# A change to a kernel

A Trainium2 kernel in raw Bass. Each change is traced through the code before it is run; then its result is given, and at the end why.

## The inputs

From the reference program:

~~~python
kernel_name = 'mk_conv_preact_d2_conv_nchw512_6dc32e'
_drawn_inputs = setup_inputs
def setup_inputs(seed: int = 0):
    np.random.seed(seed)
    _w = jnp.asarray
    def _rec_inputs():
        import jax
        import jax.numpy as jnp
        _gk = jax.random.key(seed)
        x = -9.26e-05 + 0.9999 * jax.random.normal(jax.random.fold_in(_gk, 1), (32, 512, 48, 48), jnp.float32)
        return x
    x = _rec_inputs()
    def _L0_conv_setup():
        import jax, jax.numpy as jnp
        import numpy as np
        K = 3
        M = 4
        key = jax.random.key(seed)
        ks = jax.random.split(key, 10)
        N, C, H, W = (32, 512, 48, 48)
        Cm = C // M
        P = 512
        sc = 0.05
        x = jax.random.normal(ks[0], (N, C, H, W), jnp.float32)
        Wc = jax.random.normal(ks[1], (Cm, C), jnp.float32) * sc
        bc = jax.random.normal(ks[2], (Cm,), jnp.float32) * sc
        Wkk = jax.random.normal(ks[3], (K * K,), jnp.float32) * sc
        bkk = jax.random.normal(ks[4], (K * K,), jnp.float32) * sc
        Wck = jax.random.normal(ks[5], (Cm, 2), jnp.float32) * sc
        bck = jax.random.normal(ks[6], (Cm,), jnp.float32) * sc
        b_ad = jax.random.normal(ks[7], (Cm,), jnp.float32) * sc
        Wf = jax.random.normal(ks[8], (P, Cm), jnp.float32) * sc
        bf = jax.random.normal(ks[9], (P,), jnp.float32) * sc
        return {'x': x, 'Wc': Wc, 'bc': bc, 'Wkk': Wkk, 'bkk': bkk, 'Wck': Wck, 'bck': bck, 'b_ad': b_ad, 'Wf': Wf, 'bf': bf}
    _L0_conv_all = _L0_conv_setup()
    _L0_conv_in = {k: v for k, v in _L0_conv_all.items() if k in ('Wc', 'bc', 'Wkk', 'bkk', 'Wck', 'bck', 'b_ad', 'Wf', 'bf', )}
    del _L0_conv_all
    def _L1_conv_setup():
        import jax, jax.numpy as jnp
        import numpy as np
        key = jax.random.key(seed)
        k1, k2 = jax.random.split(key)
        B, Cin, Cout, K, H, W = (32, 16, 16, 3, 256, 256)
        x = jax.random.normal(k1, (1, B * Cin, H, W), dtype=jnp.float32)
        kernels = jax.random.normal(k2, (B * Cout, Cin, K, K), dtype=jnp.float32)
        return {'x': x, 'kernels': kernels, 'batch_size': B}
    _L1_conv_all = _L1_conv_setup()
    _L1_conv_in = {k: v for k, v in _L1_conv_all.items() if k in ('kernels', )}
    del _L1_conv_all
    return {
        "x": x,
        "L0_conv_Wc": _L0_conv_in["Wc"],
        "L0_conv_bc": _L0_conv_in["bc"],
        "L0_conv_Wkk": _L0_conv_in["Wkk"],
        "L0_conv_bkk": _L0_conv_in["bkk"],
        "L0_conv_Wck": _L0_conv_in["Wck"],
        "L0_conv_bck": _L0_conv_in["bck"],
        "L0_conv_b_ad": _L0_conv_in["b_ad"],
        "L0_conv_Wf": _L0_conv_in["Wf"],
        "L0_conv_bf": _L0_conv_in["bf"],
        "L1_conv_kernels": _L1_conv_in["kernels"],
    }
def setup_inputs(seed=0):
    import zlib
    import numpy as np
    out = dict(_drawn_inputs(seed))
    spreads = {}
    factors = {'L0_conv_bc': 8.0,
     'L0_conv_Wkk': 64.0,
     'L0_conv_bkk': 27.782,
     'L0_conv_b_ad': 44.279,
     'L0_conv_bf': 24.515}
    for name, (base, spread) in spreads.items():
        noise = np.random.default_rng([zlib.crc32(name.encode()), seed]).standard_normal(out[name].shape)
        drawn = base * np.exp(spread * noise) if base else spread * noise
        out[name] = jnp.asarray(drawn.astype(out[name].dtype))
    for name, factor in factors.items():
        out[name] = (out[name] * factor).astype(out[name].dtype)
    return out
~~~

## The kernel

This version passes the check below.

~~~python
from contextlib import ExitStack
import concourse.bass as bass
from concourse import mybir
F32 = mybir.dt.float32
F32R = mybir.dt.float32r
F16 = mybir.dt.float16
ALU = mybir.AluOpType
ACT = mybir.ActivationFunctionType
AX = mybir.AxisListType
P = 128
N, C, H, W = 32, 512, 48, 48
Q = C // P
PX = H * W
CM = 128
TAPS = 9
GC = 16
GQ = P // GC
G = C // GC
OR_ = 6
IR = OR_ + 2
NB = H // OR_
M6 = OR_ * GC
BW = NB * W
ROW = 512
AT = 64
TILES = [(0, 10), (10, 10), (20, 10), (30, 10), (40, 8)]
NT = len(TILES)
MAXW = 480
EPS = 1e-5
XSCALE = 256.0
WSCALE = 8192.0
XS_RING, HL_RING, U_RING = 5, 4, 2
C_BANKS = 3
X_SLOTS = 6
X1_SLOTS = 2
T_SLOT = [0, 1, 2, 0]
UNITS = NT * Q
CUNITS = Q * OR_
PAIRS = G // 2
PER_CHUNK = PAIRS // Q
EARLY = {3: (0, 1), 4: (2, 3)}
EARLY_GROUPS = 4
AHEAD = XS_RING
C_ROUNDS = 6
C_PER_ROUND = CUNITS // C_ROUNDS
CELL = 16
BANDS = H // CELL
BAND = CELL * W
HALF = BAND // 2
STATS_IN_B = (2, 3)
STATS_LATE = (0, 1)
SQUARE_AFTER = {7: 0, 10: 1, 13: 2, 16: 3}
ROOT_AFTER = 24
SECOND_ROOT_AT = 0
SPREAD_AFTER = 0
DYN_LOW_AT = 1
SCALES_BEFORE = 2
MOMENTS_AT = {3: (0, 0), 4: (0, 1), 6: (1, 0), 7: (1, 1)}
MAXIMA_AT = {5: 0, 8: 1}
X1_SUMS_AT = 6
X1_MEANS_AT = 8
PREP_MEANS_AT = 8
PREP_VARIANCES_AT = 10
PREP_SCALED_AT = 12
def x_slot(c, odd):
    return c if c < 2 else c + 2 * odd
def partition_of(p):
    return GC * {0: 6, 7: 7}.get(p, p - 1)
CONSTS = 13
K_PARTS = 3
T_DMAS = 3
def build(nc, x, wct, bc, wkk, bkk, wck, bck, b_ad, wft, bf, kt, out):
    x_d = x.rearrange("n (q p) h w -> n q p (h w)", q=Q)
    scratch = nc.dram_tensor("x1_rows", (N, Q, OR_, P, ROW), F32, kind="Internal").ap()
    sc_w = scratch.rearrange("n q k p m -> n q p k m")
    sc_m = scratch.rearrange("n q k p m -> n k p q m")
    sc_k = scratch.rearrange("n q k (c j) m -> n q (k c) j m", j=GQ)
    with ExitStack() as ctx:
        def sb(name, shape, dt=F32):
            return ctx.enter_context(nc.sbuf_tensor(name, shape, dt))
        def bank(name):
            return ctx.enter_context(nc.psum_tensor(name, [P, 512], F32))
        def sem(name):
            return ctx.enter_context(nc.semaphore(name))
        xb = sb("xb", [P, X_SLOTS, PX])
        x1b = sb("x1b", [P, X1_SLOTS, OR_, BW])
        mrow = sb("mrow", [P, Q, W])
        tb = sb("tb", [P, 3, GQ, NB, W])
        fh = sb("fh", [P, H + 2, W + 2], F32R)
        fl = sb("fl", [P, H + 2, W + 2], F32R)
        k_h = sb("k_h", [P, G, 3, M6], F16)
        k_l = sb("k_l", [P, G, 3, M6], F16)
        xs = sb("xs", [P, 2, XS_RING * MAXW], F32R)
        hl = sb("hl", [P, HL_RING, 2, NB, W + 2], F16)
        un = sb("un", [P, U_RING, NB, W])
        dynh = sb("dynh", [P, TAPS, CM], F32R)
        dynl = sb("dynl", [P, TAPS, CM], F32R)
        dtmp = sb("dtmp", [P, TAPS, CM])
        wc = sb("wc", [P, Q, CM])
        wch = sb("wch", [P, Q, CM], F32R)
        wcl = sb("wcl", [P, Q, CM], F32R)
        wfh = sb("wfh", [P, C], F32R)
        wfl = sb("wfl", [P, C], F32R)
        rows = sb("rows", [P, 3, CM])
        ind = sb("ind", [P, GC, GQ])
        ones = sb("ones", [P, P])
        bmat = sb("bmat", [P, CM], F32R)
        onesr = sb("onesr", [P, W], F32R)
        ind8 = sb("ind8", [P, GQ])
        bcc = sb("bcc", [P, 1])
        badc = sb("badc", [P, 1])
        bfc = sb("bfc", [P, Q])
        kk9 = sb("kk9", [P, 2, TAPS])
        eps = sb("eps", [P, 2])
        kout = sb("kout", [P, 4])
        bst = sb("bst", [P, Q, 2 * BANDS, 6])
        mv = sb("mv", [P, Q, 2])
        cent = sb("cent", [P, Q, TAPS + 1])
        mx = sb("mx", [P, Q, TAPS])
        negm = sb("negm", [P, Q])
        va = sb("va", [P, 6, Q])
        ggs = sb("ggs", [P, TAPS + 1])
        gk = sb("gk", [P, TAPS])
        sums = sb("sums", [P, Q, OR_])
        nmean = sb("nmean", [P, Q])
        cen = sb("cen", [P, Q])
        m2 = sb("m2", [P, Q])
        vb = sb("vb", [P, 5, Q])
        spread = sb("spread", [P, 2, Q, GQ])
        vt = sb("vt", [P, 5, G])
        s_t = sb("s_t", [P, G])
        b_t = sb("b_t", [P, G])
        pac = [bank(f"pac{i}") for i in range(C_BANKS)]
        pb = ctx.enter_context(nc.psum_tensor("pb", [P, 2, 512], F32))
        pd = ctx.enter_context(nc.psum_tensor("pd", [P, 2, 512], F32))
        ps = bank("ps")
        const_in = sem("const_in")
        kt_in = sem("kt_in")
        pool_const = sem("pool_const")
        group_const = sem("group_const")
        bands_zero = sem("bands_zero")
        k_scaled = sem("k_scaled")
        k_hi = sem("k_hi")
        k_lo = sem("k_lo")
        kmax_all = sem("kmax_all")
        kmax_part = sem("kmax_part")
        vec_const = sem("vec_const")
        dve_const = sem("dve_const")
        behind_out = sem("behind_out")
        ahead_out = sem("ahead_out")
        dve_prep = sem("dve_prep")
        dve_dyn = sem("dve_dyn")
        dve_stat = sem("dve_stat")
        bn_done = sem("bn_done")
        max_done = sem("max_done")
        stat_ready = sem("stat_ready")
        cent_done = sem("cent_done")
        dyn_sum = sem("dyn_sum")
        dyn_hi = sem("dyn_hi")
        stat_mm = sem("stat_mm")
        stat_mm2 = sem("stat_mm2")
        stat_ready2 = sem("stat_ready2")
        sd_done = sem("sd_done")
        sd2_done = sem("sd2_done")
        negm_done = sem("negm_done")
        wc_done = sem("wc_done")
        dyn_done = sem("dyn_done")
        st_done = sem("st_done")
        mrow_done = sem("mrow_done")
        nmean_done = sem("nmean_done")
        xs_hi = sem("xs_hi")
        xs_lo = sem("xs_lo")
        a_mm = sem("a_mm")
        f_hi = sem("f_hi")
        f_lo = sem("f_lo")
        b_mm = sem("b_mm")
        y_hi = sem("y_hi")
        y_lo = sem("y_lo")
        c_mm = sem("c_mm")
        x1_done = sem("x1_done")
        cen_done = sem("cen_done")
        sq_done = sem("sq_done")
        var_done = sem("var_done")
        u_done = sem("u_done")
        hl_hi = sem("hl_hi")
        hl_lo = sem("hl_lo")
        d_mm = sem("d_mm")
        out_done = sem("out_done")
        x_in = [sem(f"x_in{c}") for c in range(Q)]
        x1_out = [sem(f"x1_out{c}") for c in range(Q)]
        t_in = [sem(f"t_in{c}") for c in range(Q)]
        stored = [sem(f"stored{c}") for c in range(Q)]
        def f32(ap):
            return ap.bitcast(F32)
        wcs = dtmp[:, 0:Q, :]
        stage = tb[:, :, :, :, :].rearrange("p a j b w -> p (a j b w)").rearrange("p (g m) -> p g m", m=M6)
        stage_flat = tb[:, :, :, :, :].rearrange("p a j b w -> p (a j b w)")
        kh_flat = k_h[:, :, :, :].rearrange("p g t m -> p (g t m)")
        kl_flat = k_l[:, :, :, :].rearrange("p g t m -> p (g t m)")
        kt_once = un[:, :, :, :].rearrange("p a b w -> p (a b w)")[:, 0:kt.shape[0] * kt.shape[1] * kt.shape[2] // P]
        kt_flat = kt.rearrange("c g m -> (c g m)").rearrange("(p m) -> p m", p=P)
        def kernel_part(i):
            m = GQ * BW
            b = (2, 0, 1)[i]
            return stage_flat[:, b * m:(b + 1) * m], kh_flat[:, b * m:(b + 1) * m], kl_flat[:, b * m:(b + 1) * m]
        def t_slot(c):
            return tb[:, T_SLOT[c], :, :, :]
        def xs_at(half, i, m):
            lo = i % XS_RING * MAXW
            return xs[:, half, lo:lo + m]
        def y_rows(half, k):
            return xs[:, half, 0:PX].rearrange("p (b k w) -> p k b w", k=OR_, w=W)[:, k]
        def pair_banks(p):
            return pb if p % 2 else pd
        def reached(eng, semaphore, value):
            if not isinstance(value, int) or value > 0:
                eng.wait_ge(semaphore, value)
        def images(eng, step):
            step(0, 0, d=False)
            step(1, 1)
            with nc.Fori(2, N - 2, 2, engines=[eng.engine], hint_back_edge=True) as n:
                step(n, 0)
                step(n + 1, 1)
            step(N - 2, 0)
            step(N - 1, 1, more=False)
        block = ctx.enter_context(nc.Block())
        @block.sync
        def _(sp):
            def load_x(n, odd, c):
                if isinstance(n, int) and n == 1 and c in STATS_IN_B:
                    sp.wait_ge(max_done, Q)
                elif c in STATS_IN_B:
                    reached(sp, x1_done, (n - 2) * CUNITS + (c + 1) * OR_)
                sp.dma_start(xb[:, x_slot(c, odd), :], x_d[n, c]).then_inc(x_in[c], 16)
            def write_x1(n, c):
                dst, made = sc_w[n, c, :, :, AT:AT + BW], n * CUNITS + (c + 1) * OR_
                sp.wait_ge(x1_done, made)
                sp.dma_start(dst, x1b[:, c % X1_SLOTS]).then_inc(x1_out[c], 16)
            def write_means(n):
                behind, ahead = sc_m[n, 0, :, :, AT + BW:AT + BW + W], sc_m[n, OR_ - 1, :, :, AT - W:AT]
                sp.wait_ge(mrow_done, n + 1)
                sp.dma_start(behind, mrow[:, :, :]).then_inc(behind_out, 16)
                sp.dma_start(ahead, mrow[:, :, :]).then_inc(ahead_out, 16)
            def load_t(n, c):
                written, free = (n + 1) * 16, n * 16
                above, below = partition_of(0), partition_of(IR - 1)
                dst = t_slot(c).rearrange("p j b w -> p j (b w)")
                whole = sc_k[n, c, :, :, AT:AT + BW]
                over = sc_k[n, c, M6 - GC:M6, :, AT - W:AT - W + BW]
                under = sc_k[n, c, 0:GC, :, AT + W:AT + W + BW]
                sp.wait_ge(x1_out[c], written)
                if c == 0:
                    sp.wait_ge(behind_out, written)
                    sp.wait_ge(ahead_out, written)
                if T_SLOT[c] in T_SLOT[:c]:
                    sp.wait_ge(stored[T_SLOT.index(T_SLOT[c])], written)
                else:
                    reached(sp, stored[Q - 1 - T_SLOT[::-1].index(T_SLOT[c])], free)
                sp.dma_start(dst[0:M6], whole).then_inc(t_in[c], 16)
                sp.dma_start(dst[above:above + GC], over).then_inc(t_in[c], 16)
                sp.dma_start(dst[below:below + GC], under).then_inc(t_in[c], 16)
            def store(n, c):
                dst, made = out[n, c], n * PAIRS + (c + 1) * PER_CHUNK
                sp.wait_ge(out_done, made)
                sp.dma_start(dst, t_slot(c)[0:M6].rearrange("p j b w -> p (j b w)")).then_inc(stored[c], 16)
            def step(n, odd, d=True, more=True):
                if d:
                    if isinstance(n, int) and n == 1:
                        sp.wait_ge(k_lo, K_PARTS)
                    for c in range(Q - 1):
                        load_t(n - 1, c)
                if more:
                    for c in STATS_IN_B:
                        load_x(n + 1, 1 - odd, c)
                for c in range(2):
                    write_x1(n, c)
                    if more and c in STATS_LATE:
                        load_x(n + 1, 1 - odd, c)
                if d:
                    store(n - 1, 0)
                write_x1(n, 2)
                if d:
                    load_t(n - 1, Q - 1)
                write_x1(n, 3)
                if d:
                    store(n - 1, 1)
                write_means(n)
                if d:
                    store(n - 1, 2)
                    store(n - 1, 3)
            for c in range(Q):
                sp.dma_start(xb[:, x_slot(c, 0), :], x_d[0, c]).then_inc(x_in[c], 16)
            for dst, src in ((wc[:, :, :], wct), (dtmp[:, 0:4, :].rearrange("p a b -> p (a b)"), wft),
                             (rows[:, 0, :], wck[0].partition_broadcast(P)), (rows[:, 1, :], wck[1].partition_broadcast(P)),
                             (rows[:, 2, :], bck.partition_broadcast(P)), (kk9[:, 0, :], wkk.partition_broadcast(P)),
                             (kk9[:, 1, :], bkk.partition_broadcast(P)), (bcc[:, :], bc.rearrange("(p a) -> p a", a=1)),
                             (badc[:, :], b_ad.rearrange("(p a) -> p a", a=1)), (bfc[:, :], bf),
                             (dtmp[0:1, Q, :], bc.rearrange("(a p) -> a p", a=1)),
                             (dtmp[32:33, Q, :], bc.rearrange("(a p) -> a p", a=1)), (kt_once, kt_flat)):
                sp.dma_start(dst, src).then_inc(const_in, 16)
            sp.wait_ge(bands_zero, 1)
            for p in range(IR):
                lo, hi = max(0, p - 2), min(OR_ - 1, p)
                k, at = partition_of(p), 2 - p + lo
                sp.dma_start(stage[k:k + GC, :, lo * GC:(hi + 1) * GC],
                             kt[:, :, at * GC:(at + hi - lo + 1) * GC]).then_inc(kt_in, 16)
            images(sp, step)
            for c in range(Q - 1):
                load_t(N - 1, c)
            store(N - 1, 0)
            load_t(N - 1, Q - 1)
            for c in range(1, Q):
                store(N - 1, c)
            for c in range(Q):
                sp.wait_ge(stored[c], N * 16)
        @block.gpsimd
        def _(pool):
            pool.memset(stage, 0.0).then_inc(bands_zero, 1)
            pool.memset(ind[:, :, :], 1.0).then_inc(pool_const, 1)
            for n, sign in enumerate((1, -1)):
                pool.wait_ge(pool_const, n + 1)
                pool.affine_select(out=ind[:, :, :], in_=ind[:, :, :], compare_op=ALU.is_ge, fill=0.0, base=0,
                                   pattern=[[-sign * GQ, GC], [-sign, GQ]], channel_multiplier=sign).then_inc(pool_const, 1)
            pool.wait_ge(kmax_part, 1)
            pool.partition_all_reduce(kout[:, 1:2], kout[:, 0:1], P, bass.bass_isa.ReduceOp.max).then_inc(kmax_all, 1)
            for i in range(K_PARTS):
                pool.wait_ge(k_hi, i + 1)
                scaled, high, low = kernel_part(i)
                pool.tensor_tensor(low, scaled, high, ALU.subtract).then_inc(k_lo, 1)
            def d_groups(n, groups):
                for g in groups:
                    pool.wait_ge(hl_hi, n * G + g + 1)
                    pool.tensor_tensor(hl[:, g % HL_RING, 1, :, 1:W + 1], un[:, g % U_RING], hl[:, g % HL_RING, 0, :, 1:W + 1],
                                       ALU.subtract).then_inc(hl_lo, 1)
            def step(n, odd, d=True, more=True):
                if d:
                    d_groups(n - 1, range(G))
            images(pool, step)
            d_groups(N - 1, range(G))
        @block.scalar
        def _(act):
            def d_groups(n, groups):
                for g in groups:
                    if g % GQ == 0:
                        act.wait_ge(t_in[g // GQ], (n + 1) * 16 * T_DMAS)
                    if g == 0:
                        act.wait_ge(st_done, n + 1)
                    reached(act, hl_lo, n * G + g - U_RING + 1)
                    act.activation(un[:, g % U_RING], t_slot(g // GQ)[:, g % GQ], ACT.Identity,
                                   bias=b_t[:, g:g + 1], scale=s_t[:, g:g + 1]).then_inc(u_done, 1)
                    act.wait_ge(u_done, n * G + g + 1)
                    reached(act, d_mm, n * G + g - HL_RING + 1)
                    act.activation(hl[:, g % HL_RING, 0, :, 1:W + 1], un[:, g % U_RING], ACT.Copy).then_inc(hl_hi, 1)
            def x_high(n, odd, i):
                t, c = divmod(i, Q)
                r0, nr = TILES[t]
                if i == 0:
                    act.wait_ge(negm_done, n + 1)
                    reached(act, c_mm, n * CUNITS)
                if i >= XS_RING:
                    act.wait_ge(a_mm, n * UNITS + i - XS_RING + 1)
                act.activation(xs_at(0, i, nr * W), xb[:, x_slot(c, odd), r0 * W:(r0 + nr) * W], ACT.Identity,
                               bias=negm[:, c:c + 1]).then_inc(xs_hi, 1)
            def f_high(n, t):
                r0, nr = TILES[t]
                act.wait_ge(a_mm, n * UNITS + Q * (t + 1))
                act.activation(fh[:, r0 + 1:r0 + 1 + nr, 1:W + 1], pac[t % 2][:, 0:nr * W].rearrange("p (r w) -> p r w", w=W),
                               ACT.Relu).then_inc(f_hi, 1)
            def y_high(n, t):
                nr = TILES[t][1]
                act.wait_ge(b_mm, n * NT + t + 1)
                act.activation(xs_at(0, t, nr * W), pb[:, t % 2, 0:nr * W], ACT.Identity, bias=badc[:, 0:1]).then_inc(y_hi, 1)
            def square(n, c):
                act.wait_ge(x1_done, n * CUNITS + (c + 1) * OR_)
                if c == 0:
                    reached(act, var_done, n)
                act.activation(cen[:, c:c + 1], sums[:, c, 0:1], ACT.Copy, scale=-1.0 / BW).then_inc(cen_done, 1)
                act.wait_ge(cen_done, n * Q + c + 1)
                reached(act, sq_done, n * Q + c)
                act.activation(fl[:, 1:H + 1, 1:W + 1], x1b[:, c % X1_SLOTS].rearrange("p k (b w) -> p (k b) w", w=W), ACT.Square,
                               bias=cen[:, c:c + 1], accum_out=m2[:, c:c + 1]).then_inc(sq_done, 1)
            def root_first(n):
                act.wait_ge(stat_mm, 3 * n + 2)
                act.activation(va[:, 3, :], ps[:, 8:8 + Q], ACT.Sqrt, bias=eps[:, 0:1]).then_inc(sd_done, 1)
            def root_second(n):
                act.wait_ge(stat_mm2, 2 * n + 2)
                act.activation(vt[:, 0, :], ps[:, 96:96 + G], ACT.Sqrt, bias=eps[:, 1:2],
                               scale=XSCALE ** -2).then_inc(sd2_done, 1)
            def dyn_high(n):
                act.wait_ge(dyn_sum, 2 * (n + 1))
                act.activation(dynh[:, :, :], dtmp[:, :, :], ACT.Relu).then_inc(dyn_hi, 1)
            def kernels(i):
                if i == 0:
                    act.wait_ge(kt_in, IR * 16)
                    act.wait_ge(vec_const, 2)
                scaled, high, _ = kernel_part(i)
                act.activation(scaled, scaled, ACT.Copy, scale=kout[:, 0:1]).then_inc(k_scaled, 1)
                act.wait_ge(k_scaled, i + 1)
                act.activation(high, scaled, ACT.Copy).then_inc(k_hi, 1)
            def step(n, odd, d=True, more=True):
                for t in range(NT):
                    for i in range(t * Q, (t + 1) * Q):
                        if i >= AHEAD:
                            x_high(n, odd, i)
                    if t:
                        f_high(n, t - 1)
                f_high(n, NT - 1)
                for t in range(NT):
                    if t in EARLY and d:
                        d_groups(n - 1, EARLY[t])
                    y_high(n, t)
                    if t == SECOND_ROOT_AT and d:
                        root_second(n - 1)
                    if not d and t < K_PARTS:
                        kernels(t)
                for g in range(EARLY_GROUPS, G):
                    if d:
                        d_groups(n - 1, [g])
                    if g in SQUARE_AFTER:
                        square(n, SQUARE_AFTER[g])
                    if g == ROOT_AFTER and more:
                        root_first(n + 1)
                if more:
                    for i in range(AHEAD):
                        x_high(n + 1, 1 - odd, i)
                    dyn_high(n + 1)
            act.wait_ge(vec_const, 1)
            root_first(0)
            for i in range(AHEAD):
                x_high(0, 0, i)
            dyn_high(0)
            images(act, step)
            root_second(N - 1)
            d_groups(N - 1, range(G))
        @block.vector
        def _(vec):
            def chain(semaphore, n, per_image):
                count = [0]
                def go(ins):
                    count[0] += 1
                    assert count[0] <= per_image
                    ins.then_inc(semaphore, 1)
                    vec.wait_ge(semaphore, n * per_image + count[0])
                return go
            go_const = chain(dve_const, 0, 5)
            def memsets():
                vec.memset(f32(fh[:, :, :]), 0.0)
                vec.memset(f32(fl[:, :, :]), 0.0)
                vec.memset(hl[:, :, :, :, :], 0.0)
                vec.memset(f32(onesr[:, :]), 1.0)
                vec.memset(ones[:, :], 1.0 / GC)
                vec.memset(f32(bmat[:, :]), 0.0)
                vec.memset(eps[:, 0:1], EPS)
                vec.memset(eps[:, 1:2], EPS / XSCALE ** 2).then_inc(vec_const, 1)
            def groups():
                vec.wait_ge(pool_const, 3)
                vec.tensor_reduce(ind8[:, :], ind[:, :, :].rearrange("p c j -> p j c"), AX.X, ALU.add).then_inc(group_const, 1)
                vec.wait_ge(group_const, 1)
                vec.tensor_scalar(ind[:, :, :], ind8[:, :].unsqueeze(1).to_broadcast([P, GC, GQ]), 1.0 / GC, None,
                                  ALU.mult).then_inc(group_const, 1)
            def kernel_maximum():
                vec.wait_ge(const_in, CONSTS * 16)
                vec.tensor_reduce(kout[:, 0:1], kt_once, AX.X, ALU.max, apply_absolute_value=True).then_inc(kmax_part, 1)
            def constants():
                vec.wait_ge(vec_const, 1)
                wf32 = dtmp[:, 0:4, :].rearrange("p a b -> p (a b)")
                vec.tensor_copy(bmat[0:1, :], dtmp[0:1, Q, :])
                vec.tensor_copy(bmat[32:33, :], dtmp[32:33, Q, :])
                go_const(vec.tensor_copy(wfh[:, :], wf32))
                vec.tensor_tensor(wfl[:, :], wf32, f32(wfh[:, :]), ALU.subtract)
                go_const(vec.tensor_tensor(dtmp[32:33, Q + 1, :], dtmp[32:33, Q, :], f32(bmat[32:33, :]), ALU.subtract))
                go_const(vec.tensor_copy(bmat[32:33, :], dtmp[32:33, Q + 1, :]))
                vec.wait_ge(kmax_all, 1)
                go_const(vec.tensor_scalar(kout[:, 3:4], kout[:, 1:2], 1e-30, 1.0 / WSCALE, ALU.max, ALU.mult))
                go_const(vec.reciprocal(kout[:, 0:1], kout[:, 3:4]))
                vec.tensor_scalar(kout[:, 2:3], kout[:, 3:4], 1.0 / XSCALE, None, ALU.mult).then_inc(vec_const, 1)
            def inverse_root(out_, sd, half_v, go):
                go(vec.reciprocal(out_, sd))
                go(vec.tensor_tensor(sd, out_, out_, ALU.mult))
                go(vec.tensor_tensor(sd, sd, half_v, ALU.mult))
                return vec.scalar_tensor_tensor(out=out_, in0=sd, scalar=1.5, in1=out_, op0=ALU.add, op1=ALU.mult)
            def moments(n, odd, c, parts=range(2 * BANDS)):
                vec.wait_ge(x_in[c], (n + 1) * 16)
                for i in parts:
                    ins = vec.bn_stats(bst[:, c, i, :], xb[:, x_slot(c, odd), i * HALF:(i + 1) * HALF])
                if parts[-1] == 2 * BANDS - 1:
                    ins.then_inc(bn_done, 1)
            def maxima(n, odd, c):
                for band in range(BANDS):
                    src = xb[:, x_slot(c, odd), band * BAND:(band + 1) * BAND]
                    ins = vec.tensor_reduce(mx[:, c, 3 * band:3 * band + 3], src.rearrange("p (r l w) -> p l r w", r=CELL, l=3),
                                            AX.XY, ALU.max)
                ins.then_inc(max_done, 1)
            PREP_LINKS = 8
            def prep_means(n):
                vec.wait_ge(max_done, Q * (n + 1))
                vec.wait_ge(bn_done, Q * (n + 1))
                vec.tensor_copy(cent[:, :, 0:TAPS], mx[:, :, :])
                for c in range(Q):
                    ins = vec.bn_aggr(mv[:, c, :], bst[:, c].rearrange("p t s -> p (t s)"))
                ins.then_inc(stat_ready, 1)
            def prep_variances(n):
                vec.wait_ge(stat_mm, 3 * n + 1)
                vec.tensor_scalar(negm[:, :], ps[:, 0:Q], -1.0, None, ALU.mult).then_inc(negm_done, 1)
                vec.wait_ge(negm_done, n + 1)
                vec.tensor_tensor(va[:, 0, :], mv[:, :, 0], negm[:, :], ALU.add).then_inc(dve_prep, 1)
                vec.wait_ge(dve_prep, PREP_LINKS * n + 1)
                vec.tensor_tensor(va[:, 1, :], va[:, 0, :], va[:, 0, :], ALU.mult).then_inc(dve_prep, 1)
                vec.wait_ge(dve_prep, PREP_LINKS * n + 2)
                vec.tensor_tensor(va[:, 2, :], va[:, 1, :], mv[:, :, 1], ALU.add).then_inc(stat_ready, 1)
                for c in range(Q):
                    vec.tensor_scalar(cent[:, c, 0:TAPS], cent[:, c, 0:TAPS], negm[:, c:c + 1], None, ALU.add)
                vec.tensor_copy(cent[:, :, TAPS], va[:, 0, :]).then_inc(cent_done, 1)
            def prep_scaled(n, step):
                if step == 0:
                    at = [2]
                    def go(ins):
                        at[0] += 1
                        ins.then_inc(dve_prep, 1)
                        vec.wait_ge(dve_prep, PREP_LINKS * n + at[0])
                    vec.wait_ge(sd_done, n + 1)
                    go(vec.tensor_scalar(va[:, 4, :], ps[:, 8:8 + Q], EPS, -0.5, ALU.add, ALU.mult))
                    inverse_root(va[:, 5, :], va[:, 3, :], va[:, 4, :], go).then_inc(dve_prep, 1)
                    assert at[0] == 6
                elif step == 1:
                    vec.wait_ge(dve_prep, PREP_LINKS * n + 7)
                    for c in range(Q):
                        ins = vec.tensor_scalar(wcs[:, c, :], wc[:, c, :], va[:, 5, c:c + 1], None, ALU.mult)
                    ins.then_inc(stat_ready, 1)
                else:
                    vec.wait_ge(stat_ready, 3 * (n + 1))
                    vec.tensor_copy(wch[:, :, :], wcs[:, :, :]).then_inc(dve_prep, 1)
                    vec.wait_ge(dve_prep, PREP_LINKS * (n + 1))
                    vec.tensor_tensor(wcl[:, :, :], wcs[:, :, :], f32(wch[:, :, :]), ALU.subtract).then_inc(wc_done, 1)
            DYN_LINKS = 4
            DYN_HALVES = (range(5, TAPS), range(5))
            def dyn_inputs(n):
                vec.wait_ge(stat_mm, 3 * n + 3)
                vec.tensor_scalar(ggs[:, :], ps[:, 16:16 + TAPS + 1], bcc[:, 0:1], 0.0, ALU.add, ALU.max).then_inc(dve_dyn, 1)
                vec.wait_ge(dve_dyn, DYN_LINKS * n + 1)
                vec.scalar_tensor_tensor(out=gk[:, :], in0=kk9[:, 0, :], scalar=ggs[:, TAPS:TAPS + 1], in1=kk9[:, 1, :],
                                         op0=ALU.mult, op1=ALU.add).then_inc(dve_dyn, 1)
            def dyn_maxima(n, taps):
                for k in taps:
                    ins = vec.scalar_tensor_tensor(out=dtmp[:, k, :], in0=rows[:, 1, :], scalar=ggs[:, k:k + 1], in1=rows[:, 2, :],
                                                   op0=ALU.mult, op1=ALU.add)
                ins.then_inc(dve_dyn, 1)
            def dyn_global(n, taps):
                vec.wait_ge(dve_dyn, DYN_LINKS * (n + 1))
                for k in taps:
                    ins = vec.scalar_tensor_tensor(out=dtmp[:, k, :], in0=rows[:, 0, :], scalar=gk[:, k:k + 1], in1=dtmp[:, k, :],
                                                   op0=ALU.mult, op1=ALU.add)
                ins.then_inc(dyn_sum, 1)
            def dyn_low(n):
                vec.wait_ge(dyn_hi, n + 1)
                vec.scalar_tensor_tensor(out=dynl[:, :, :], in0=dtmp[:, :, :], scalar=0.0, in1=f32(dynh[:, :, :]),
                                         op0=ALU.max, op1=ALU.subtract).then_inc(dyn_done, 1)
            STAT_LINKS = 11
            def x1_means(n):
                vec.wait_ge(x1_done, (n + 1) * CUNITS)
                vec.tensor_reduce(vb[:, 0, :], sums[:, :, :], AX.X, ALU.add).then_inc(dve_stat, 1)
                vec.wait_ge(dve_stat, STAT_LINKS * n + 1)
                vec.tensor_scalar(nmean[:, :], vb[:, 0, :], -1.0 / PX, None, ALU.mult).then_inc(nmean_done, 1)
            def x1_group_means(n):
                vec.wait_ge(stat_mm2, 2 * n + 1)
                reached(vec, behind_out, n * 16)
                reached(vec, ahead_out, n * 16)
                vec.tensor_scalar(mrow[:, :, :], ps[:, 32:32 + Q].unsqueeze(2).to_broadcast([P, Q, W]), -1.0, None,
                                  ALU.mult).then_inc(mrow_done, 1)
                vec.tensor_tensor(vb[:, 1, :], ps[:, 32:32 + Q], nmean[:, :], ALU.subtract).then_inc(dve_stat, 1)
                vec.wait_ge(dve_stat, STAT_LINKS * n + 2)
                vec.tensor_tensor(vb[:, 2, :], vb[:, 1, :], vb[:, 1, :], ALU.mult).then_inc(dve_stat, 1)
                vec.wait_ge(cen_done, (n + 1) * Q)
                vec.tensor_tensor(vb[:, 3, :], cen[:, :], nmean[:, :], ALU.subtract).then_inc(dve_stat, 1)
                vec.wait_ge(dve_stat, STAT_LINKS * n + 4)
                vec.tensor_tensor(vb[:, 3, :], vb[:, 3, :], vb[:, 3, :], ALU.mult).then_inc(dve_stat, 1)
                vec.wait_ge(dve_stat, STAT_LINKS * n + 5)
                vec.tensor_tensor(vb[:, 2, :], vb[:, 2, :], vb[:, 3, :], ALU.subtract).then_inc(dve_stat, 1)
            def x1_variances(n):
                vec.wait_ge(sq_done, (n + 1) * Q)
                vec.wait_ge(dve_stat, STAT_LINKS * n + 6)
                vec.scalar_tensor_tensor(out=vb[:, 0, :], in0=m2[:, :], scalar=1.0 / PX, in1=vb[:, 2, :],
                                         op0=ALU.mult, op1=ALU.add).then_inc(var_done, 1)
                vec.wait_ge(var_done, n + 1)
                mask = ind8[:, :].unsqueeze(1).to_broadcast([P, Q, GQ])
                vec.tensor_tensor(spread[:, 0], nmean[:, :].unsqueeze(2).to_broadcast([P, Q, GQ]), mask, ALU.mult)
                vec.tensor_tensor(spread[:, 1], vb[:, 0, :].unsqueeze(2).to_broadcast([P, Q, GQ]), mask,
                                  ALU.mult).then_inc(stat_ready2, 1)
            SCALE_STEPS = 6
            def x1_scales(n, step):
                if step:
                    vec.wait_ge(dve_stat, STAT_LINKS * n + 6 + step)
                if step == 0:
                    vec.wait_ge(sd2_done, n + 1)
                    vec.tensor_scalar(vt[:, 1, :], ps[:, 96:96 + G], -0.5 * XSCALE ** -2, -0.5 * EPS * XSCALE ** -2, ALU.mult,
                                      ALU.add).then_inc(dve_stat, 1)
                elif step == 1:
                    reached(vec, u_done, n * G)
                    vec.reciprocal(s_t[:, :], vt[:, 0, :]).then_inc(dve_stat, 1)
                elif step == 2:
                    vec.tensor_tensor(vt[:, 0, :], s_t[:, :], s_t[:, :], ALU.mult).then_inc(dve_stat, 1)
                elif step == 3:
                    vec.tensor_tensor(vt[:, 0, :], vt[:, 0, :], vt[:, 1, :], ALU.mult).then_inc(dve_stat, 1)
                elif step == 4:
                    vec.scalar_tensor_tensor(out=s_t[:, :], in0=vt[:, 0, :], scalar=1.5, in1=s_t[:, :], op0=ALU.add,
                                             op1=ALU.mult).then_inc(dve_stat, 1)
                else:
                    vec.tensor_tensor(b_t[:, :], ps[:, 64:64 + G], s_t[:, :], ALU.mult).then_inc(st_done, 1)
            def x_low(n, odd, i):
                t, c = divmod(i, Q)
                r0, nr = TILES[t]
                vec.wait_ge(xs_hi, n * UNITS + i + 1)
                vec.scalar_tensor_tensor(out=xs_at(1, i, nr * W), in0=xb[:, x_slot(c, odd), r0 * W:(r0 + nr) * W],
                                         scalar=negm[:, c:c + 1], in1=f32(xs_at(0, i, nr * W)),
                                         op0=ALU.add, op1=ALU.subtract).then_inc(xs_lo, 1)
            def f_low(n, t):
                r0, nr = TILES[t]
                vec.wait_ge(f_hi, n * NT + t + 1)
                if t == 0:
                    reached(vec, sq_done, n * Q)
                vec.scalar_tensor_tensor(out=fl[:, r0 + 1:r0 + 1 + nr, 1:W + 1],
                                         in0=pac[t % 2][:, 0:nr * W].rearrange("p (r w) -> p r w", w=W), scalar=0.0,
                                         in1=f32(fh[:, r0 + 1:r0 + 1 + nr, 1:W + 1]), op0=ALU.max,
                                         op1=ALU.subtract).then_inc(f_lo, 1)
            def y_low(n, t):
                nr = TILES[t][1]
                vec.wait_ge(y_hi, n * NT + t + 1)
                vec.scalar_tensor_tensor(out=xs_at(1, t, nr * W), in0=pb[:, t % 2, 0:nr * W], scalar=badc[:, 0:1],
                                         in1=f32(xs_at(0, t, nr * W)), op0=ALU.add, op1=ALU.subtract).then_inc(y_lo, 1)
            def residual(n, odd, u):
                c, k = divmod(u, OR_)
                if k == 0:
                    if c < X1_SLOTS:
                        reached(vec, x1_out[c + X1_SLOTS], n * 16)
                        reached(vec, sq_done, n * Q)
                    else:
                        vec.wait_ge(x1_out[c - X1_SLOTS], (n + 1) * 16)
                        vec.wait_ge(sq_done, n * Q + c - X1_SLOTS + 1)
                vec.wait_ge(c_mm, n * CUNITS + u + 1)
                vec.scalar_tensor_tensor(
                    out=x1b[:, c % X1_SLOTS, k, :].rearrange("p (b w) -> p b w", w=W),
                    in0=pac[u % C_BANKS][:, 0:BW].rearrange("p (b w) -> p b w", w=W), scalar=bfc[:, c:c + 1],
                    in1=xb[:, x_slot(c, odd), :].rearrange("p (b k w) -> p k b w", k=OR_, w=W)[:, k],
                    op0=ALU.add, op1=ALU.add, accum_out=sums[:, c, k:k + 1]).then_inc(x1_done, 1)
            def output(n, p):
                vec.wait_ge(d_mm, n * G + 2 * (p + 1))
                at = 2 * p % GQ
                dst = t_slot(p // PER_CHUNK)[0:M6, at:at + 2].rearrange("p j b w -> p j (b w)")
                vec.scalar_tensor_tensor(out=dst, in0=pair_banks(p)[0:M6, :, 0:BW], scalar=kout[0:M6, 2:3], in1=dst,
                                         op0=ALU.mult, op1=ALU.add).then_inc(out_done, 1)
            def step(n, odd, d=True, more=True):
                for t in range(NT):
                    for i in range(t * Q, (t + 1) * Q):
                        if i >= AHEAD:
                            x_low(n, odd, i)
                    if t:
                        f_low(n, t - 1)
                    if t == DYN_LOW_AT:
                        dyn_low(n)
                f_low(n, NT - 1)
                if d:
                    x1_variances(n - 1)
                y_low(n, 0)
                for t in range(1, NT):
                    if t == SCALES_BEFORE and d:
                        for i in range(SCALE_STEPS):
                            x1_scales(n - 1, i)
                    if more and t <= len(STATS_IN_B):
                        moments(n + 1, 1 - odd, STATS_IN_B[t - 1])
                        maxima(n + 1, 1 - odd, STATS_IN_B[t - 1])
                    y_low(n, t)
                for r in range(PAIRS):
                    if d:
                        output(n - 1, r)
                    if r < C_ROUNDS:
                        for u in range(r * C_PER_ROUND, (r + 1) * C_PER_ROUND):
                            residual(n, odd, u)
                    if more and r in MOMENTS_AT:
                        c, part = MOMENTS_AT[r]
                        moments(n + 1, 1 - odd, c, range(part * BANDS, (part + 1) * BANDS))
                    if more and r in MAXIMA_AT:
                        maxima(n + 1, 1 - odd, MAXIMA_AT[r])
                    if r == X1_SUMS_AT:
                        x1_means(n)
                    if r == X1_MEANS_AT:
                        x1_group_means(n)
                    if more:
                        if r == PREP_MEANS_AT:
                            prep_means(n + 1)
                        if r == PREP_VARIANCES_AT:
                            prep_variances(n + 1)
                        if r == PREP_SCALED_AT:
                            prep_scaled(n + 1, 0)
                            prep_scaled(n + 1, 1)
                        if r == PREP_SCALED_AT + 1:
                            prep_scaled(n + 1, 2)
                        if r == PREP_SCALED_AT + 2:
                            dyn_inputs(n + 1)
                            for part in DYN_HALVES:
                                dyn_maxima(n + 1, part)
                        if r == PREP_SCALED_AT + 3:
                            for part in DYN_HALVES:
                                dyn_global(n + 1, part)
                if more:
                    for i in range(AHEAD):
                        x_low(n + 1, 1 - odd, i)
            memsets()
            groups()
            for c in range(Q):
                moments(0, 0, c)
                maxima(0, 0, c)
            prep_means(0)
            kernel_maximum()
            prep_variances(0)
            constants()
            for i in range(3):
                prep_scaled(0, i)
            dyn_inputs(0)
            for part in DYN_HALVES:
                dyn_maxima(0, part)
            for part in DYN_HALVES:
                dyn_global(0, part)
            for i in range(AHEAD):
                x_low(0, 0, i)
            images(vec, step)
            x1_variances(N - 1)
            for i in range(SCALE_STEPS):
                x1_scales(N - 1, i)
            for p in range(PAIRS):
                output(N - 1, p)
        @block.tensor
        def _(pe):
            def three(acc, high_w, low_w, high_x, low_x, start, stop):
                pe.matmul(acc, high_w, high_x, start=start, stop=False)
                pe.matmul(acc, high_w, low_x, start=False, stop=False)
                return pe.matmul(acc, low_w, high_x, start=False, stop=stop)
            def a_tile(n, t):
                nr = TILES[t][1]
                if t >= 2:
                    pe.wait_ge(f_lo, n * NT + t - 1)
                acc = pac[t % 2][:, 0:nr * W]
                pe.matmul(acc.rearrange("p (r w) -> p r w", w=W), bmat[:, :], onesr[:, :].unsqueeze(1).to_broadcast([P, nr, W]),
                          start=True, stop=False)
                for c in range(Q):
                    i = t * Q + c
                    pe.wait_ge(xs_lo, n * UNITS + i + 1)
                    three(acc, wch[:, c, :], wcl[:, c, :], xs_at(0, i, nr * W), xs_at(1, i, nr * W),
                          False, c == Q - 1).then_inc(a_mm, 1)
            def b_tile(n, t):
                r0, nr = TILES[t]
                pe.wait_ge(f_lo, n * NT + min(t + 2, NT))
                if t >= 2:
                    pe.wait_ge(y_lo, n * NT + t - 1)
                acc = pb[:, t % 2, 0:nr * W].rearrange("p (r w) -> p r w", w=W)
                for k in range(TAPS):
                    dy, dx = divmod(k, 3)
                    ins = three(acc, dynh[:, k, :], dynl[:, k, :], fh[:, r0 + dy:r0 + dy + nr, dx:dx + W],
                                fl[:, r0 + dy:r0 + dy + nr, dx:dx + W], k == 0, k == TAPS - 1)
                ins.then_inc(b_mm, 1)
            def c_unit(n, u):
                c, k = divmod(u, OR_)
                if u == 0:
                    pe.wait_ge(y_lo, (n + 1) * NT)
                if u >= C_BANKS:
                    pe.wait_ge(x1_done, n * CUNITS + u - C_BANKS + 1)
                three(pac[u % C_BANKS][:, 0:BW].rearrange("p (b w) -> p b w", w=W), wfh[:, c * P:(c + 1) * P], wfl[:, c * P:(c + 1) * P],
                      y_rows(0, k), y_rows(1, k), True, True).then_inc(c_mm, 1)
            def d_pair(n, p):
                reached(pe, out_done, n * PAIRS + p - 1)
                for g in (2 * p, 2 * p + 1):
                    pe.wait_ge(hl_lo, n * G + g + 1)
                    acc = pair_banks(p)[0:M6, g % 2, 0:BW].rearrange("p (b w) -> p b w", w=W)
                    s = g % HL_RING
                    for dx in range(3):
                        ins = three(acc, k_h[:, g, dx, :], k_l[:, g, dx, :], hl[:, s, 0, :, dx:dx + W], hl[:, s, 1, :, dx:dx + W],
                                    dx == 0, dx == 2)
                    ins.then_inc(d_mm, 1)
            def group_mean(n):
                pe.wait_ge(stat_ready, 3 * n + 1)
                pe.matmul(ps[:, 0:Q], ind_m, mv[:, :, 0], start=True, stop=True).then_inc(stat_mm, 1)
            def group_variance(n):
                pe.wait_ge(stat_ready, 3 * n + 2)
                pe.matmul(ps[:, 8:8 + Q], ind_m, va[:, 2, :], start=True, stop=True).then_inc(stat_mm, 1)
            def kernel_inputs(n):
                pe.wait_ge(stat_ready, 3 * n + 3)
                pe.wait_ge(cent_done, n + 1)
                for c in range(Q):
                    ins = pe.matmul(ps[:, 16:16 + TAPS + 1], wcs[:, c, :], cent[:, c, :], start=c == 0, stop=c == Q - 1)
                ins.then_inc(stat_mm, 1)
            def x1_group_means(n):
                pe.wait_ge(nmean_done, n + 1)
                pe.matmul(ps[:, 32:32 + Q], ind_m, nmean[:, :], start=True, stop=True).then_inc(stat_mm2, 1)
            def x1_spread(n):
                pe.wait_ge(stat_ready2, n + 1)
                pe.matmul(ps[:, 64:64 + 2 * G], ones[:, :], spread[:, :, :, :].rearrange("p a q j -> p (a q j)"),
                          start=True, stop=True).then_inc(stat_mm2, 1)
            def step(n, odd, d=True, more=True):
                pe.wait_ge(wc_done, n + 1)
                reached(pe, x1_done, n * CUNITS)
                for t in range(NT):
                    a_tile(n, t)
                pe.wait_ge(dyn_done, n + 1)
                if d:
                    reached(pe, out_done, (n - 1) * PAIRS)
                for t in range(NT):
                    b_tile(n, t)
                    if t == SPREAD_AFTER and d:
                        x1_spread(n - 1)
                for r in range(PAIRS):
                    if d:
                        if isinstance(n, int) and n == 1 and r == 0:
                            pe.wait_ge(k_lo, K_PARTS)
                        d_pair(n - 1, r)
                    if r < C_ROUNDS:
                        for u in range(r * C_PER_ROUND, (r + 1) * C_PER_ROUND):
                            c_unit(n, u)
                    if r == X1_MEANS_AT - 1:
                        x1_group_means(n)
                    if more:
                        if r == PREP_VARIANCES_AT - 1:
                            group_mean(n + 1)
                        if r == PREP_VARIANCES_AT:
                            group_variance(n + 1)
                        if r == PREP_SCALED_AT + 1:
                            kernel_inputs(n + 1)
            ind_m = ind[:, :, :].rearrange("p c j -> p (c j)")
            pe.wait_ge(group_const, 2)
            group_mean(0)
            group_variance(0)
            pe.wait_ge(vec_const, 2)
            kernel_inputs(0)
            images(pe, step)
            x1_spread(N - 1)
            for p in range(PAIRS):
                d_pair(N - 1, p)
INPUTS = ["x", "wct", "bc", "wkk", "bkk", "wck", "bck", "b_ad", "wft", "bf", "kt"]
def kernel(x, L0_conv_Wc, L0_conv_bc, L0_conv_Wkk, L0_conv_bkk, L0_conv_Wck, L0_conv_bck, L0_conv_b_ad, L0_conv_Wf,
           L0_conv_bf, L1_conv_kernels):
    import numpy as np
    from concourse import bacc
    from concourse.bass_utils import run_bass_kernel_spmd
    laid_out = {
        "x": np.asarray(x).reshape(N, Q, GQ, GC, H, W).transpose(0, 1, 3, 2, 4, 5).reshape(N, C, H, W),
        "wct": np.asarray(L0_conv_Wc).reshape(CM, Q, GQ, GC).transpose(3, 2, 1, 0).reshape(P, Q, CM),
        "bc": np.asarray(L0_conv_bc),
        "wkk": np.asarray(L0_conv_Wkk),
        "bkk": np.asarray(L0_conv_bkk),
        "wck": np.asarray(L0_conv_Wck).T,
        "bck": np.asarray(L0_conv_bck),
        "b_ad": np.asarray(L0_conv_b_ad),
        "wft": np.asarray(L0_conv_Wf).T.reshape(CM, Q, GQ, GC).transpose(0, 1, 3, 2).reshape(CM, C),
        "bf": np.asarray(L0_conv_bf).reshape(Q, GQ, GC).transpose(2, 1, 0).reshape(P, Q),
        "kt": np.asarray(L1_conv_kernels).reshape(G, GC, GC, 3, 3).transpose(2, 0, 4, 3, 1)[:, :, :, ::-1, :].reshape(GC, G * 3, 3 * GC),
    }
    nc = bacc.Bacc("TRN2", target_bir_lowering=False, num_devices=1, dynamic_dma_scratch_size=1024)
    arrays, aps = {}, {}
    for name in INPUTS:
        a = np.ascontiguousarray(laid_out[name])
        arrays[name] = a
        aps[name] = nc.dram_tensor(name, a.shape, mybir.dt.from_np(a.dtype), kind="ExternalInput").ap()
    out = nc.dram_tensor("out", (N, Q, M6, GQ * BW), F32, kind="ExternalOutput").ap()
    build(nc, *[aps[name] for name in INPUTS], out)
    r = run_bass_kernel_spmd(nc, [arrays], core_ids=[0])
    got = r.results[0]["out"].reshape(N, Q, OR_, GC, GQ, NB, W)
    return np.ascontiguousarray(got.transpose(0, 1, 4, 3, 5, 2, 6)).reshape(N, C, H, W)
~~~

## The check

Each version is built for the chip and then run in the instruction-level simulator with its race detector on. The run must end, and the outputs must be finite and agree with the reference within bounds. A version can fail by a data race, a semaphore race, a deadlock, NaN or inf, wrong values, a read of memory that it has not written, or a refusal by the build. The simulator fills memory that was never written with NaN and refuses most reads of bytes that still belong to an earlier tile. The race detector takes semaphore waits and drains, with what follows from them, as order. Queue order serves between TensorE's matmuls and transposes, except in the row-tile case below; on another engine it does not order a compute instruction's write after an earlier compute instruction's read, whatever the distance. It also counts as data races, when nothing orders them, two engines on one PSUM bank and 32-partition quadrant, reads included; two matmuls from different row tiles of one tiling mode into one bank and quadrant; and two Pool instructions in which different Q7 cores both read or both write the same 16 partitions, the cores being counted from each operand's start partition. A wait on an engine's compute instruction covers its earlier compute instructions. Most reads of SBUF or PSUM bytes last written under another tensor's name are refused, padding included.

## Change 1, to the kernel above

~~~diff
--- before.py
+++ after.py
@@ -31,9 +31,10 @@
 WSCALE = 8192.0
 XS_RING, HL_RING, U_RING = 5, 4, 2
 C_BANKS = 3
-X_SLOTS = 6
+X_SLOTS = 7
 X1_SLOTS = 2
-T_SLOT = [0, 1, 2, 0]
+T_SLOTS = 2
+T_SLOT = [0, 1, 0, 1]
 UNITS = NT * Q
 CUNITS = Q * OR_
 PAIRS = G // 2
@@ -47,23 +48,23 @@
 BANDS = H // CELL
 BAND = CELL * W
 HALF = BAND // 2
-STATS_IN_B = (2, 3)
-STATS_LATE = (0, 1)
+STATS_IN_B = (1, 2, 3)
+STATS_LATE = (0,)
 SQUARE_AFTER = {7: 0, 10: 1, 13: 2, 16: 3}
-ROOT_AFTER = 24
+ROOT_AFTER = 22
 SECOND_ROOT_AT = 0
 SPREAD_AFTER = 0
 DYN_LOW_AT = 1
 SCALES_BEFORE = 2
-MOMENTS_AT = {3: (0, 0), 4: (0, 1), 6: (1, 0), 7: (1, 1)}
-MAXIMA_AT = {5: 0, 8: 1}
+MOMENTS_AT = {3: (0, 0), 4: (0, 1)}
+MAXIMA_AT = {5: 0}
 X1_SUMS_AT = 6
 X1_MEANS_AT = 8
-PREP_MEANS_AT = 8
-PREP_VARIANCES_AT = 10
-PREP_SCALED_AT = 12
+PREP_MEANS_AT = 7
+PREP_VARIANCES_AT = 9
+PREP_SCALED_AT = 11
 def x_slot(c, odd):
-    return c if c < 2 else c + 2 * odd
+    return c if c < 1 else c + 3 * odd
 def partition_of(p):
     return GC * {0: 6, 7: 7}.get(p, p - 1)
 CONSTS = 13
@@ -82,10 +83,9 @@
             return ctx.enter_context(nc.psum_tensor(name, [P, 512], F32))
         def sem(name):
             return ctx.enter_context(nc.semaphore(name))
-        xb = sb("xb", [P, X_SLOTS, PX])
+        big = sb("big", [P, X_SLOTS * PX + T_SLOTS * GQ * BW])
         x1b = sb("x1b", [P, X1_SLOTS, OR_, BW])
         mrow = sb("mrow", [P, Q, W])
-        tb = sb("tb", [P, 3, GQ, NB, W])
         fh = sb("fh", [P, H + 2, W + 2], F32R)
         fl = sb("fl", [P, H + 2, W + 2], F32R)
         k_h = sb("k_h", [P, G, 3, M6], F16)
@@ -193,8 +193,10 @@
         def f32(ap):
             return ap.bitcast(F32)
         wcs = dtmp[:, 0:Q, :]
-        stage = tb[:, :, :, :, :].rearrange("p a j b w -> p (a j b w)").rearrange("p (g m) -> p g m", m=M6)
-        stage_flat = tb[:, :, :, :, :].rearrange("p a j b w -> p (a j b w)")
+        xb = big[:, 0:X_SLOTS * PX].rearrange("p (s m) -> p s m", m=PX)
+        tb = big[:, X_SLOTS * PX:].rearrange("p (a j b w) -> p a j b w", a=T_SLOTS, j=GQ, w=W)
+        stage_flat = big[:, X_SLOTS * PX + T_SLOTS * GQ * BW - G * M6 * 3:]
+        stage = stage_flat.rearrange("p (g m) -> p g m", m=M6)
         kh_flat = k_h[:, :, :, :].rearrange("p g t m -> p (g t m)")
         kl_flat = k_l[:, :, :, :].rearrange("p g t m -> p (g t m)")
         kt_once = un[:, :, :, :].rearrange("p a b w -> p (a b w)")[:, 0:kt.shape[0] * kt.shape[1] * kt.shape[2] // P]
@@ -229,6 +231,7 @@
             def load_x(n, odd, c):
                 if isinstance(n, int) and n == 1 and c in STATS_IN_B:
                     sp.wait_ge(max_done, Q)
+                    sp.wait_ge(k_lo, K_PARTS)
                 elif c in STATS_IN_B:
                     reached(sp, x1_done, (n - 2) * CUNITS + (c + 1) * OR_)
                 sp.dma_start(xb[:, x_slot(c, odd), :], x_d[n, c]).then_inc(x_in[c], 16)
@@ -267,7 +270,7 @@
                 if d:
                     if isinstance(n, int) and n == 1:
                         sp.wait_ge(k_lo, K_PARTS)
-                    for c in range(Q - 1):
+                    for c in range(2):
                         load_t(n - 1, c)
                 if more:
                     for c in STATS_IN_B:
@@ -280,10 +283,11 @@
                     store(n - 1, 0)
                 write_x1(n, 2)
                 if d:
-                    load_t(n - 1, Q - 1)
+                    load_t(n - 1, 2)
                 write_x1(n, 3)
                 if d:
                     store(n - 1, 1)
+                    load_t(n - 1, 3)
                 write_means(n)
                 if d:
                     store(n - 1, 2)
@@ -305,11 +309,12 @@
                 sp.dma_start(stage[k:k + GC, :, lo * GC:(hi + 1) * GC],
                              kt[:, :, at * GC:(at + hi - lo + 1) * GC]).then_inc(kt_in, 16)
             images(sp, step)
-            for c in range(Q - 1):
+            for c in range(2):
                 load_t(N - 1, c)
-            store(N - 1, 0)
-            load_t(N - 1, Q - 1)
-            for c in range(1, Q):
+            for c in range(2):
+                store(N - 1, c)
+                load_t(N - 1, c + 2)
+            for c in range(2, Q):
                 store(N - 1, c)
             for c in range(Q):
                 sp.wait_ge(stored[c], N * 16)
~~~

### Trace

1. Hunks in order.
- Constants: `X_SLOTS` 6→7; `T_SLOT` becomes `[0, 1, 0, 1]` over `T_SLOTS = 2`.
- Schedule: `STATS_IN_B` gains chunk 1; `STATS_LATE` is chunk 0 only. `ROOT_AFTER` 24→22. `MOMENTS_AT`/`MAXIMA_AT` keep only chunk 0. `PREP_MEANS_AT` 8→7, `PREP_VARIANCES_AT` 10→9, `PREP_SCALED_AT` 12→11. `x_slot` doubles chunks 1–3.
- Allocation: `big` replaces `xb` and `tb`.
- Views: `xb`, `tb`, `stage_flat`, `stage` are cut from `big`.
- `load_x`: extra `k_lo` wait for image 1.
- `step` on sync: two `load_t` up front, chunk 2 after `write_x1(n, 2)`, chunk 3 after `store(n - 1, 1)`.
- Tail: the same pairing for image N-1.

2. Space and views. `big` holds 7*2304 + 2*8*384 = 16128 + 6144 = 22272 floats, 89088 bytes; before, 55296 + 36864 = 92160 bytes. Use shrinks by 3072 bytes. `stage_flat` starts at 22272 - 9216 = 13056 and has 9216 floats, 96 groups of 96. Slot 5 is 11520–13823 and slot 6 is 13824–16127, so `stage` covers the last 768 floats of slot 5, all of slot 6 and both T slots. All views share one tensor name.

3. Could image 0 or 1 of x collide with `stage`? Image 0 uses slots 0–3, floats 0–9215, below 13056. Image 1 uses slots 0, 4, 5, 6. Chunks 1–3 wait `sp.wait_ge(k_lo, K_PARTS)`. Each `k_lo` comes from the Pool subtract that reads the last use of `scaled`, after the scalar writes ordered by `k_hi`. All three parts are finished before slots 5 and 6 are overwritten. `load_t(0, ...)` has its own `k_lo` wait. Closed.

4. Could that new wait deadlock? In `step(0)`, vector does `y_low(0, 0)`, then `moments(1, 1, 1)`, waiting for `x_in[1]` ≥ 32. This needs `k_lo` = 3, hence `kernels(2)`, issued after `y_high(0, 2)`, hence `b_mm` ≥ 3. `b_tile(0, 2)` needs `f_lo` ≥ 4 and `y_lo` ≥ 1, both issued before the moments. The Pool subtracts need only `k_hi`. Sync issued `kt` before `images`. No cycle.

5. Slot reuse of x. `load_x(2, 0, 1)` waits `x1_done` ≥ 12, the end of image 0's chunk 1, the previous tenant of slot 1. A middle trip, n = 10, c = 3, waits 8*24 + 24 = 216, image 8's last residual. Chunk 0 stays in one slot and follows `write_x1(n, 0)`, which waits for its six residuals. Earlier vector reads are covered by `x1_done`; scalar reads by the `xs_hi` chain. Closed.

6. T slots. For c = 0 the reversed list `[1, 0, 1, 0]` has slot 0 at index 1, so the wait is on `stored[2]`; for c = 1 it is `stored[3]`; c = 2 waits `stored[0]`, c = 3 waits `stored[1]`, both at (n+1)*16. Each names the slot's previous tenant. The stores wait `out_done`. Closed for data.

7. Does later loading of chunk 2 block anything? Group 16 needs `t_in[2]`, from `load_t(n-1, 2)`, after `store(n-1, 0)` (outputs 0–3, r = 3) and `write_x1(n, 2)` (18 residuals, r = 4). Residual 12 needs `square` 0 after g = 7, and residual 18 needs `square` 1 after g = 10; neither needs g = 16. Group 24 needs `store(n-1, 1)`, eight outputs, r = 7. Outputs 8 and 12 are the first that need these groups. The tail alternates store and load consistently. No cycle.

8. Statistics counts. `t <= len(STATS_IN_B)` gives t = 1, 2, 3 for chunks 1, 2, 3; chunk 0 comes at r = 3, 4, 5. `bn_done` and `max_done` still rise by four per image, all issued before `prep_means` at r = 7. `ROOT_AFTER = 22`: `group_variance` at r = 9 on PE follows `prep_variances` at r = 9, which needs only groups up to 19. Closed.

9. Does moving `prep_means` to r = 7 disturb bank `ps`? The bank holds columns 0:4 (`group_mean`) and 32:36 (`x1_group_means`). Vector at r = 8 still runs `x1_group_means(n)`, reading `ps[:, 32:32 + Q]` twice: the `mrow` write and `vb[:, 1, :]`. PE at the end of r = 7 (`X1_MEANS_AT - 1`) writes columns 32:36, and at the end of r = 8 (`PREP_VARIANCES_AT - 1`) runs `group_mean(n + 1)`, writing columns 0:4 of the same bank and all four quadrants.

10. What orders the two? `group_mean(n + 1)` waits `stat_ready` ≥ 3(n+1)+1. That increment is on the last `bn_aggr` of `prep_means(n + 1)`, now at r = 7, before vector's r = 8 reads. In the earlier version it sat at r = 8 after `x1_group_means(n)` in the same trip, so the wait covered both reads. With n = 0: vector's `stat_ready` reaches 4 at r = 7; PE does `x1_group_means(0)` (`stat_mm2` = 1) and may at once issue `group_mean(1)`; vector, released by `stat_mm2` = 1, reads `ps`. No semaphore joins those reads to that matmul.

11. Could `d_pair` supply the order in later images? At n ≥ 1, PE's `d_pair(n - 1, 8)` waits `out_done` ≥ (n-1)*16 + 7, i.e. output 6. Vector's output 8 waits for `d_pair` 8 itself, and its `ps` reads follow output 8. PE is thus free to run `group_mean` while vector is still at output 8 or the reads. In image 0, `d` is false and even this is absent. The Trainium skill's PSUM page says a TensorE write and a VectorE read in one bank and quadrant collide even at disjoint columns.

12. Other `ps` accesses: `group_variance` waits `stat_ready` +2, raised by `prep_variances` at r = 9, after the r = 8 reads. `root_first` waits `stat_mm`, and `kernel_inputs` waits for the third `stat_ready`, which follows `sd_done`. These hold.

13. Weighing: views, loads, slot reuse and progress close. The unordered pair in step 10 exists in image 0 on every schedule and is met first. The values could still come out right in columns, but the race detector counts the shared bank. Forecast: a data race on bank `ps` between vector's `x1_group_means` reads and PE's `group_mean(n + 1)`.

Verdict before the run: it fails with a data race (chance of passing: 4 in 100).

### Result

The version failed with a data race.

~~~text
PsumBankConflict: PSUM bank conflict (core 0): DVE READ(ps) and the earlier PE WRITE(ps) both use PSUM bank 7, partitions 0-31, and nothing orders them: the earlier instruction is PE instruction #280 and engine DVE is only synchronized with PE instructions through #279.
Prior Instruction I-5527 :  PE Matmult wait:S[stat_ready]>=4 out=[dt.float32@ps_set:[[512, 128], [1, 4]]] in=[dt.float32@mv_set:[[8, 128], [2, 4]], dt.float32@ind_set:[[128, 128], [1, 128]]] start_tensor_calc=True stop_tensor_calc=True tile_size=(128, 128) tile_position=(0, 0)  update:S[stat_mm]++1
Current Instruction I-3292 : DVE TensorScalarPtr wait:S[stat_mm2]>=1 out=[dt.float32@mrow_set:[[192, 128], [1, 192]]] in=[dt.float32@ps_set+32:[[512, 128], [1, 4], [0, 48]], -1] op0=AluOpType.mult reverse0=False op1=AluOpType.bypass reverse1=False apply_transpose=False is_tensor_scalar_addr=False is_scalar_tensor_tensor=False is_tensor_tensor_scan=False negate_second_output=False  update:S[mrow_done]++1
~~~

## Trying a fix

Step 10 found it: PE #280, the Matmult waiting `stat_ready` >= 4, is `group_mean(1)`; DVE's `mrow` TensorScalarPtr, waiting `stat_mm2` >= 1, reads `ps` and knows PE only through #279. PE needs a wait covering both reads; `mrow_done` on the second supplies it and keeps `PREP_MEANS_AT = 7`.

~~~diff
--- before.py
+++ after.py
@@ -571,7 +571,7 @@
                 reached(vec, behind_out, n * 16)
                 reached(vec, ahead_out, n * 16)
+                vec.tensor_tensor(vb[:, 1, :], ps[:, 32:32 + Q], nmean[:, :], ALU.subtract).then_inc(dve_stat, 1)
                 vec.tensor_scalar(mrow[:, :, :], ps[:, 32:32 + Q].unsqueeze(2).to_broadcast([P, Q, W]), -1.0, None,
                                   ALU.mult).then_inc(mrow_done, 1)
-                vec.tensor_tensor(vb[:, 1, :], ps[:, 32:32 + Q], nmean[:, :], ALU.subtract).then_inc(dve_stat, 1)
                 vec.wait_ge(dve_stat, STAT_LINKS * n + 2)
                 vec.tensor_tensor(vb[:, 2, :], vb[:, 1, :], vb[:, 1, :], ALU.mult).then_inc(dve_stat, 1)
@@ -783,4 +783,5 @@
             def group_mean(n):
                 pe.wait_ge(stat_ready, 3 * n + 1)
+                reached(pe, mrow_done, n)
                 pe.matmul(ps[:, 0:Q], ind_m, mv[:, :, 0], start=True, stop=True).then_inc(stat_mm, 1)
             def group_variance(n):
~~~

For image n+1, `group_mean` waits `mrow_done` >= n+1, now raised by the later `ps` read and so covering `vb[:, 1, :]`. `group_mean(0)` skips the wait. PE has already issued `x1_group_means(n)` and `d_pair(n - 1, 8)`, and both reads precede vector's `cen_done` wait, so no cycle appears. The DVE reads need no order between themselves, and `dve_stat` keeps its count. The remaining risk is a second fault in the new schedule or views. Chance of passing: 88 in 100.

The patched version passed the check.

The run confirms that the program passes with both reads ahead of the counted `mrow_done`; it was not run on a chip. The patch cures the fault and keeps `PREP_MEANS_AT = 7`. It gives up a little freedom: `group_mean(n + 1)` now also waits for vector's two reads, and the `mrow` write follows the `vb[:, 1, :]` one. The waits for `behind_out` and `ahead_out` in front of those reads add nothing for PE: for n = 0 they are skipped, and for later images `d_pair(n - 1, 0)` already depends on `load_t(n - 1, 0)`, which waits for the same counts.

## Why change 1 failed

The deciding rule, in the check's text and the Trainium skill's PSUM page, is that two engines on one bank and quadrant need ordering, disjoint columns included. Before the change, `x1_group_means(n)` and `prep_means(n + 1)` both stood at vector's trip 8, in that order, so the `stat_ready` increment also covered the reads.

By that page the chip does not arbitrate: it raises `PSUM_COLLISION`, and colliding reads mostly return wrong data. So the hazard is real on a chip; whether these two short accesses would overlap in time was not run.

The trace in hindsight. Step 10 decided it, and step 9 had named the bank and the column ranges. The patched version keeps the `big` views, the T-slot alternation and the new `k_lo` wait, so its simulator pass agrees with steps 2 to 7.

To carry over. When a stage constant moves a semaphore increment earlier on one engine, list the reads and writes before the old place that the wait on it also protected. Check those in PSUM by bank and quadrant, not by column.
